# A change to a kernel

A Trainium2 kernel in Tile for eight cores. Each change is traced through the code before it is run; then its result is given, and at the end why.

## The inputs

From the reference program:

~~~python
kernel_name = 'mk_adj_preln_d4_adj_r2_de08dc'
~~~

The reference program's inputs, by name, type and shape, before any split over the cores:

~~~text
x: bfloat16 [8, 1024, 256]
adj: bfloat16 [1024, 1024]
L0_gnn_weight: bfloat16 [256, 256]
L0_gnn_bias: bfloat16 [256]
L1_gnn_weight: bfloat16 [256, 256]
L1_gnn_bias: bfloat16 [256]
L2_gnn_w_qkv: bfloat16 [256, 768]
L2_gnn_w_proj: bfloat16 [256, 256]
L2_gnn_b_proj: bfloat16 [256]
L2_gnn_ln_gamma: bfloat16 [256]
L2_gnn_ln_beta: bfloat16 [256]
L3_gnn_Wq: bfloat16 [256, 256]
L3_gnn_bq: bfloat16 [256]
L3_gnn_Wk: bfloat16 [256, 256]
L3_gnn_bk: bfloat16 [256]
L3_gnn_Wv: bfloat16 [256, 256]
L3_gnn_bv: bfloat16 [256]
L3_gnn_Wo: bfloat16 [256, 256]
L3_gnn_bo: bfloat16 [256]
~~~

## The kernel

This version passes the check below.

~~~python
from concourse import mybir
import concourse.bass as bass
from concourse.masks import make_identity
F32 = mybir.dt.float32
BF = mybir.dt.bfloat16
AF = mybir.ActivationFunctionType
ALU = mybir.AluOpType
AX = mybir.AxisListType
NT = 8
H2 = 512
SCALE = 32.0 ** -0.5
LAG = 3
def input_shard_spec():
    return {"x": (("core_a", "core_b", "hbm"), None, None)}
def kernel(tc, ins, outs):
    nc = tc.nc
    with (
        tc.sbuf_pool(name="c", bufs=1) as c,
        tc.sbuf_pool(name="w", bufs=2) as w,
        tc.sbuf_pool(name="pp", bufs=3) as pp,
        tc.psum_pool(name="ps", bufs=3) as ps,
        tc.psum_pool(name="po", bufs=1) as po,
    ):
        nc.scalar.preload_act_table_set("natural_log_exp_and_others")
        def const(shape, dt, name, tag=None, bufs=1):
            return c.tile(shape, dt, name=name, tag=tag or name, bufs=bufs)
        x_bf = const([128, NT, 256], BF, "x_bf")
        nc.sync.dma_start(out=x_bf[:], in_=ins["x"][0].rearrange("(p t) d -> p t d", t=NT))
        adj = const([128, NT, 1024], BF, "adj", "A")
        adj_src = ins["adj"][:, :].rearrange("(p t) m -> p t m", t=NT)
        for t in range(NT):
            (nc.scalar if t % 2 == 0 else nc.sync).dma_start(out=adj[:, t, :], in_=adj_src[:, t, :])
        ident = const([128, 128], BF, "ident")
        make_identity(nc, ident[:])
        ones = const([128, 128], BF, "ones")
        nc.gpsimd.memset(ones[:], 1.0)
        zeros = const([128, 512], BF, "zeros")
        nc.vector.memset(zeros[:], 0.0)
        eps = const([128, 1], F32, "eps")
        nc.gpsimd.memset(eps[:], 1e-5)
        def load_w(name, ncols):
            t_ = const([128, 2, ncols], BF, "W" + name)
            nc.sync.dma_start(out=t_[:], in_=ins[name][:, :].rearrange("(k p) o -> p k o", p=128))
            return t_
        def load_bc(name):
            t_ = const([128, 256], BF, "B" + name)
            nc.sync.dma_start(out=t_[:], in_=ins[name][:].unsqueeze(0).broadcast_to([128, 256]))
            return t_
        def load_row(name):
            t_ = const([1, 256], BF, "R" + name)
            nc.sync.dma_start(out=t_[:], in_=ins[name][:].unsqueeze(0))
            return t_
        def load_col(name):
            t_ = const([128, 2], BF, "C" + name)
            nc.sync.dma_start(out=t_[:], in_=ins[name][:].rearrange("(k p) -> p k", p=128))
            f_ = const([128, 2], F32, "F" + name)
            nc.gpsimd.tensor_copy(f_[:], t_[:])
            return f_
        W0 = load_w("L0_gnn_weight", 256)
        b0 = load_row("L0_gnn_bias")
        W1 = load_w("L1_gnn_weight", 256)
        b1 = load_bc("L1_gnn_bias")
        Wqkv = load_w("L2_gnn_w_qkv", 768)
        Wp = load_w("L2_gnn_w_proj", 256)
        bp = load_row("L2_gnn_b_proj")
        gam = load_bc("L2_gnn_ln_gamma")
        bet = load_bc("L2_gnn_ln_beta")
        Wq = load_w("L3_gnn_Wq", 256)
        Wk = load_w("L3_gnn_Wk", 256)
        Wv = load_w("L3_gnn_Wv", 256)
        Wo = load_w("L3_gnn_Wo", 256)
        bq = load_col("L3_gnn_bq")
        bk = load_col("L3_gnn_bk")
        bv = load_row("L3_gnn_bv")
        bo = load_row("L3_gnn_bo")
        def psum(dt=F32):
            return ps.tile([128, 2, 512 if dt == F32 else 1024], dt, name="S", tag="S")
        def ln_coeffs(srcs, tag, rowscale=None):
            n = len(srcs)
            st = w.tile([128, n, 6], F32, name="st" + tag)
            mv = w.tile([128, n, 2], F32, name="mv" + tag)
            for i in range(n):
                nc.vector.bn_stats(st[:, i, :], srcs[i])
            for i in range(n):
                nc.vector.bn_aggr(mv[:, i, :], st[:, i, :])
            rs = w.tile([128, n], F32, name="rs" + tag)
            nc.scalar.activation(rs[:], mv[:, :, 1], AF.Ln, bias=eps[:])
            nc.scalar.activation(rs[:], rs[:], AF.Exp, scale=-0.5)
            if rowscale is not None:
                nc.vector.tensor_tensor(rs[:], rs[:], rowscale, op=ALU.mult)
            nb = w.tile([128, n], F32, name="nb" + tag)
            nc.vector.scalar_tensor_tensor(nb[:], mv[:, :, 0], -1.0, rs[:], op0=ALU.mult, op1=ALU.mult)
            return rs, nb
        def ln_relu(src, dst, hf, rowscale=None, steady=False):
            ts = range(hf * 4, hf * 4 + 4)
            rs, nb = ln_coeffs([src[:, t, :] for t in ts], "h", None if rowscale is None else rowscale[:, hf * 4 : hf * 4 + 4])
            for i, t in enumerate(ts):
                sc, bi = rs[:, i : i + 1], nb[:, i : i + 1]
                if steady:
                    eng = nc.gpsimd if i % 2 else nc.vector
                    eng.tensor_scalar(dst[:, t, :], src[:, t, :], sc, bi, op0=ALU.mult, op1=ALU.add)
                elif i % 2 == 0:
                    nc.scalar.activation(dst[:, t, :], src[:, t, :], AF.Relu, scale=sc, bias=bi)
                else:
                    nc.vector.tensor_scalar(dst[:, t, :], src[:, t, :], sc, bi, op0=ALU.mult, op1=ALU.add)
                    nc.vector.tensor_scalar(dst[:, t, :], dst[:, t, :], 0.0, None, op0=ALU.max)
        evac_i = [0]
        def evac(dst, src, both=True):
            evac_i[0] += 1
            if both and evac_i[0] % 2:
                nc.scalar.activation(dst, src, AF.Copy)
            else:
                nc.vector.tensor_copy(dst, src)
        h0 = const([128, NT, 256], BF, "h0", "hh", 2)
        adjT = const([128, NT, 1024], BF, "adjT")
        deg = const([128, NT], F32, "deg")
        maskT = const([128, NT, 1024], BF, "maskT", "M")
        amx = const([128, NT], F32, "amx")
        ET = const([128, NT, 1024], BF, "ET")
        x1 = const([128, NT, 256], F32, "x1", "xx", 2)
        x1b = x1
        h1 = const([128, NT, 256], BF, "h1", "hh", 2)
        x2 = const([128, NT, 256], F32, "x2", "xx", 2)
        x2b = x2
        rdeg = const([128, NT], F32, "rdeg")
        dpos = const([128, NT], F32, "dpos")
        def transpose_adj(t0):
            tp = psum(BF)
            for a in range(2):
                blk = adj[:, t0 + a, :].rearrange("p (q s) -> p s q", s=NT)
                for s in range(NT):
                    nc.tensor.transpose(tp[:, a, s * 128 : (s + 1) * 128], blk[:, s, :], ident[:])
            return tp
        def adj_evac(t0, tp):
            for a in range(2):
                t = t0 + a
                dst, src = adjT[:, :, t * 128 : (t + 1) * 128], tp[:, a, :].rearrange("p (s q) -> p s q", s=NT)
                if a == 0:
                    nc.scalar.activation(dst, src, AF.Copy)
                else:
                    nc.vector.tensor_copy(dst, src)
        def degree(t):
            junk = w.tile([128, 1024], BF, name="junk", tag="df")
            nc.scalar.activation(junk[:], adj[:, t, :], AF.Copy, accum_out=deg[:, t : t + 1])
        def row_max():
            n = 512
            src = adj
            while n >= 64:
                nc.vector.tensor_tensor(ET[:, :, 0:n], src[:, :, 0:n], src[:, :, n : 2 * n], op=ALU.max)
                src = ET
                n //= 2
            nc.vector.reduce_max(amx[:].unsqueeze(2), ET[:, :, 0:64], axis=AX.X)
        def mask_rows(t):
            nc.vector.tensor_scalar(maskT[:, t, :], adjT[:, t, :], 0.0, None, op0=ALU.not_equal)
        def e_diff(t):
            nc.vector.tensor_scalar(adj[:, t, :], adj[:, t, :], amx[:, t : t + 1], None, op0=ALU.subtract)
        def e_rows(t):
            tp = po.tile([128, 1024], BF, name="O" if t % 2 else "Z")
            blk = adj[:, t, :].rearrange("p (q s) -> p s q", s=NT)
            for s in range(NT):
                nc.tensor.transpose(tp[:, s * 128 : (s + 1) * 128], blk[:, s, :], ident[:])
            nc.scalar.activation(ET[:, :, t * 128 : (t + 1) * 128], tp[:].rearrange("p (s q) -> p s q", s=NT), AF.Exp, scale=1e9)
        def y_mm(yp, h, nh, ms, ds=(0, 1)):
            for d in ds:
                for m in ms:
                    nc.tensor.matmul(
                        yp[:, d, :], lhsT=h[:, m, d * 128 : (d + 1) * 128], rhs=adjT[:, m, nh * H2 : (nh + 1) * H2],
                        start=(m == 0), stop=(m == NT - 1),
                    )
        def y_evac(yp, act=False):
            yT = w.tile([128, 2, 512], BF, name="yT")
            if act:
                nc.scalar.activation(yT[:, 0, :], yp[:, 0, :], AF.Copy)
            else:
                nc.vector.tensor_copy(yT[:, 0, :], yp[:, 0, :])
            nc.scalar.activation(yT[:, 1, :], yp[:, 1, :], AF.Copy)
            return yT
        def gconv_z(yT, W, nh, brow):
            zp = psum()
            for i in range(4):
                o_ = zp[:, i // 2, (i % 2) * 256 : (i % 2 + 1) * 256]
                for d in range(2):
                    nc.tensor.matmul(o_, lhsT=yT[:, d, i * 128 : (i + 1) * 128], rhs=W[:, d, :], start=(d == 0), stop=(d == 1 and brow is None))
                if brow is not None:
                    nc.tensor.matmul(o_, lhsT=ones[0:1, :], rhs=brow[0:1, :], start=False, stop=True)
            return zp
        def fin0(nh, zp):
            for a in range(2):
                t = nh * 4 + a * 2
                nc.vector.tensor_tensor(
                    x1[:, t : t + 2, :].rearrange("p t d -> p (t d)"), zp[:, a, :], x_bf[:, t : t + 2, :].rearrange("p t d -> p (t d)"), op=ALU.add
                )
        def fin1(nh, zp):
            for i in range(4):
                t = nh * 4 + i
                nc.vector.scalar_tensor_tensor(
                    x2[:, t, :], zp[:, i // 2, (i % 2) * 256 : (i % 2 + 1) * 256], rdeg[:, t : t + 1], x1b[:, t, :], op0=ALU.mult, op1=ALU.add
                )
        def ln1(hf):
            ln_relu(x1, h1, hf, rowscale=rdeg)
            for t in range(hf * 4, hf * 4 + 4):
                nc.gpsimd.tensor_tensor(x1b[:, t, :], x1[:, t, :], b1[:], op=ALU.add)
        def qkv(hbuf, T, nh, wq, wk, wv, cols, bvrow, relu, both):
            hT, QT, KT, V = T
            ns = slice(nh * H2, (nh + 1) * H2)
            def do_t():
                tp = psum(BF)
                for d in range(2):
                    for i in range(4):
                        nc.tensor.transpose(tp[:, d, i * 128 : (i + 1) * 128], hbuf[:, nh * 4 + i, d * 128 : (d + 1) * 128], ident[:])
                for d in range(2):
                    if relu:
                        nc.vector.tensor_scalar(hT[:, d, ns], tp[:, d, 0:512], 0.0, None, op0=ALU.max)
                    else:
                        evac(hT[:, d, ns], tp[:, d, 0:512], both)
            def do_qk(dst, wt, bi):
                qp = psum()
                for g in range(2):
                    for d in range(2):
                        nc.tensor.matmul(qp[:, g, :], lhsT=wt(d)[:, g * 128 : (g + 1) * 128], rhs=hT[:, d, ns], start=(d == 0), stop=(d == 1))
                    if cols is None:
                        evac(dst[:, g, ns], qp[:, g, :], both)
                    else:
                        nc.vector.tensor_scalar(dst[:, g, ns], qp[:, g, :], cols[bi][:, g : g + 1], None, op0=ALU.add)
            def do_v():
                vp = psum()
                for i in range(4):
                    t = nh * 4 + i
                    o_ = vp[:, i // 2, (i % 2) * 256 : (i % 2 + 1) * 256]
                    for d in range(2):
                        nc.tensor.matmul(o_, lhsT=hT[:, d, t * 128 : (t + 1) * 128], rhs=wv(d), start=(d == 0), stop=(d == 1 and bvrow is None))
                    if bvrow is not None:
                        nc.tensor.matmul(o_, lhsT=ones[0:1, :], rhs=bvrow[0:1, :], start=False, stop=True)
                for a in range(2):
                    evac(V[:, nh * 4 + a * 2 : nh * 4 + a * 2 + 2, :].rearrange("p t d -> p (t d)"), vp[:, a, :], both)
            return [do_t, lambda: do_qk(KT, wk, 1), lambda: do_qk(QT, wq, 0), do_v]
        def qkv_tiles(tag):
            return (
                const([128, 2, 1024], BF, "hT" + tag, "hT", 1), const([128, 2, 1024], BF, "QT" + tag, "QT", 2),
                const([128, 2, 1024], BF, "KT" + tag, "KT", 2), const([128, NT, 256], BF, "V" + tag, "V", 2),
            )
        h2 = const([128, NT, 256], BF, "h2", "hh", 2)
        T2 = qkv_tiles("2")
        side = []
        unit_i = [0]
        def qkv2(hf):
            return qkv(h2, T2, hf, lambda d: Wqkv[:, d, 0:256], lambda d: Wqkv[:, d, 256:512], lambda d: Wqkv[:, d, 512:768], None, None, False, True)
        ET_ = mybir.EngineType
        with tc.manual_schedule(engines={ET_.PE, ET_.DVE, ET_.Activation}):
            warm = psum()
            for i in range(8):
                nc.tensor.matmul(warm[:, i % 2, :], lhsT=ones[:], rhs=zeros[:], start=True, stop=True)
            tps = [transpose_adj(0)]
            ln_relu(x_bf, h0, 0)
            adj_evac(0, tps[0])
            tps.append(transpose_adj(2))
            ln_relu(x_bf, h0, 1)
            adj_evac(2, tps[1])
            for t in (4, 6):
                adj_evac(t, transpose_adj(t))
            for t in range(5):
                degree(t)
            yp0, yp1 = psum(), psum()
            y_mm(yp0, h0, 0, range(8))
            row_max()
            yT0 = y_evac(yp0)
            y_mm(yp1, h0, 1, range(8), (0,))
            for t in range(5, 8):
                degree(t)
            zp0 = gconv_z(yT0, W0, 0, b0)
            nc.vector.tensor_scalar(dpos[:], deg[:], 0.0, None, op0=ALU.is_gt)
            nc.vector.tensor_scalar(rdeg[:], deg[:], 1e-18, None, op0=ALU.max)
            nc.scalar.activation(rdeg[:], rdeg[:], AF.Ln)
            nc.scalar.activation(rdeg[:], rdeg[:], AF.Exp, scale=-0.5)
            nc.vector.tensor_tensor(rdeg[:], rdeg[:], dpos[:], op=ALU.mult)
            for t in range(0, 4):
                e_diff(t)
            fin0(0, zp0)
            y_mm(yp1, h0, 1, range(8), (1,))
            yT1 = y_evac(yp1, True)
            ln1(0)
            zp1 = gconv_z(yT1, W0, 1, b0)
            e_rows(0)
            yps = [psum(), psum()]
            for nh in range(2):
                y_mm(yps[nh], h1, nh, range(4))
            fin0(1, zp1)
            ln1(1)
            y_mm(yps[0], h1, 0, range(4, 8))
            y_mm(yps[1], h1, 1, range(4, 8))
            for t in range(4, NT):
                e_diff(t)
            e_rows(1)
            for t in range(NT):
                mask_rows(t)
            yT0 = y_evac(yps[0])
            zp0 = gconv_z(yT0, W1, 0, None)
            yT1 = y_evac(yps[1], True)
            fin1(0, zp0)
            zp1 = gconv_z(yT1, W1, 1, None)
            ln_relu(x2, h2, 0)
            fin1(1, zp1)
            for t in range(2, NT):
                e_rows(t)
            fs = qkv2(0)
            fs[0]()
            fs[1]()
            fs[2]()
            ln_relu(x2, h2, 1)
            fs[3]()
        for i, f in enumerate(qkv2(1)):
            side.append((1 + 2 * i, f))
        for t in range(NT):
            nc.gpsimd.tensor_tensor(x2b[:, t, :], x2[:, t, :], bet[:], op=ALU.add)
        x3 = const([128, NT, 256], F32, "x3", "xx", 2)
        h3 = const([128, NT, 256], BF, "h3", "hh", 2)
        T3 = qkv_tiles("3")
        def proj(OT, Wt, brow, nt):
            op_ = psum()
            res = []
            for i in range(nt):
                o_ = op_[:, i // 2, (i % 2) * 256 : (i % 2 + 1) * 256]
                for g in range(2):
                    nc.tensor.matmul(o_, lhsT=OT[:, g, i * 128 : (i + 1) * 128], rhs=Wt[:, g, :], start=(g == 0), stop=False)
                nc.tensor.matmul(o_, lhsT=ones[0:1, :], rhs=brow[0:1, :], start=False, stop=True)
                res.append(o_)
            return res
        def tail2(t0, nt, OT):
            u0 = unit_i[0]
            side.append((u0 + 3, lambda: tail2_a(t0, nt, OT)))
            fs = qkv(h3, T3, t0 // 4, lambda d: Wq[:, d, :], lambda d: Wk[:, d, :], lambda d: Wv[:, d, :], (bq, bk), bv, True, False)
            for i, f in enumerate(fs):
                side.append((u0 + 10 + i, f))
        def tail2_a(t0, nt, OT):
            hf = t0 // 4
            ops = proj(OT, Wp, bp, nt)
            rs, nb = ln_coeffs(ops, "t")
            s1 = w.tile([128, 4, 256], F32, name="s1", bufs=1)
            u = w.tile([128, 4, 256], BF, name="u", bufs=1)
            for i in range(nt):
                nc.vector.tensor_scalar(u[:, i, :], ops[i], rs[:, i : i + 1], nb[:, i : i + 1], op0=ALU.mult, op1=ALU.add)
                nc.vector.tensor_tensor(s1[:, i, :], ops[i], x2b[:, t0 + i, :], op=ALU.add)
                eng = nc.gpsimd if i % 2 else nc.vector
                eng.tensor_tensor(u[:, i, :], u[:, i, :], gam[:], op=ALU.mult)
                eng.tensor_tensor(x3[:, t0 + i, :], s1[:, i, :], u[:, i, :], op=ALU.add)
            ln_relu(x3, h3, hf, steady=True)
        everyB = []
        def tail3(t0, nt, OT):
            side.append((unit_i[0] + 3, lambda: tail3_a(t0, nt, OT)))
        def tail3_a(t0, nt, OT):
            ops = proj(OT, Wo, bo, nt)
            mine = w.tile([128, nt, 256], BF, name="mine%d" % nt)
            for i in range(nt):
                nc.vector.tensor_tensor(mine[:, i, :], ops[i], x3[:, t0 + i, :], op=ALU.add)
            if t0 == 0:
                every = const([128, 8, nt * 256], BF, "everyA", "A")
            else:
                if t0 == 4:
                    everyB.append(const([128, 2, 8, 512], BF, "everyB", "M"))
                every = everyB[0][:, t0 // 2 - 2]
            with tc.collective(replica_groups=[list(range(8))], shared_outs=[every[:]], sems=1) as cc:
                (recv,) = cc.sems
                cc.remote_dma_broadcast_einops(
                    every[:], mine[:].rearrange("p a b -> p (a b)"), remote_sem=recv, repeat="R p f -> S p R f"
                )
                cc.wait_inc(recv, 16, acquire=[every[:]])
            dst = outs[0][:, :, :].rearrange("r (p t) d -> p r t d", t=NT)
            for r in range(8):
                (nc.sync if r % 2 else nc.scalar).dma_start(
                    out=dst[:, r, t0 : t0 + nt, :].rearrange("p t d -> p (t d)"), in_=every[:, r, :],
                )
        class Pass:
            def __init__(self, T, mask, tail, t0, nt, g, shared):
                self.__dict__.update(locals())
                self.cnt = 0
                self.O = None
        backlog = []
        def emit_exp(ps_, kts, hp):
            hT, QT, KT, V = ps_.T
            q0, nq = ps_.t0 * 128, ps_.nt * 128
            g = ps_.g
            S = psum()
            for jj in range(2):
                j = hp * 2 + jj
                sl = slice(32 * j, 32 * j + 32)
                for ki, kt in enumerate(kts):
                    nc.tensor.matmul(
                        S[:, jj, ki * nq : (ki + 1) * nq], lhsT=KT[sl, g, kt * 128 : (kt + 1) * 128], rhs=QT[sl, g, q0 : q0 + nq],
                        start=True, stop=True,
                    )
            P = pp.tile([128, 2, 512], BF, name="P")
            nc.scalar.activation(P[:], S[:], AF.Exp, scale=SCALE)
            PM = pp.tile([128, 2, 512], BF, name="PM", bufs=14)
            if len(kts) == 1:
                mk = ps_.mask[:, kts[0], q0 : q0 + nq].unsqueeze(1).broadcast_to([128, 2, nq])
                nc.vector.tensor_tensor(PM[:], P[:], mk, op=ALU.mult)
            else:
                mk = ps_.mask[:, kts[0] : kts[-1] + 1, q0 : q0 + nq]
                for jj in range(2):
                    nc.vector.tensor_tensor(
                        PM[:, jj, :].rearrange("p (k q) -> p k q", k=len(kts)), P[:, jj, :].rearrange("p (k q) -> p k q", k=len(kts)),
                        mk, op=ALU.mult,
                    )
            return PM
        def emit_pv(ps_, kts, PMs):
            hT, QT, KT, V = ps_.T
            nq = ps_.nt * 128
            if ps_.O is None:
                ps_.O = po.tile([128, 512], F32, name="O")
                ps_.Z = po.tile([128, 512], F32, name="Z")
            for ki, kt in enumerate(kts):
                for dst, is_o in ((ps_.O, True), (ps_.Z, False)):
                    for j in range(4):
                        hh = ps_.g * 4 + j
                        sl = slice(32 * j, 32 * j + 32)
                        nc.tensor.matmul(
                            dst[sl, 0:nq], lhsT=V[:, kt, hh * 32 : hh * 32 + 32] if is_o else ones[:, 0:32],
                            rhs=PMs[j // 2][:, j % 2, ki * nq : (ki + 1) * nq],
                            start=(ps_.cnt == 0), stop=(ps_.cnt == NT - 1),
                        )
                ps_.cnt += 1
            if ps_.cnt == NT:
                nb_ = nq // 32
                zt = w.tile([128, 512], F32, name="zt", bufs=1)
                rzs = w.tile([128, 16], F32, name="rzs")
                rz = w.tile([128, 512], F32, name="rz")
                nc.vector.transpose(zt[:, 0:nq], ps_.Z[:, 0:nq])
                nc.vector.reciprocal(rzs[:, 0:nb_], zt[:, 0:nq].rearrange("p (b r) -> p b r", r=32)[:, :, 0])
                nc.vector.transpose(rz[:, 0:nq], rzs[:, 0:nb_].unsqueeze(2).broadcast_to([128, nb_, 32]))
                OT = ps_.shared
                nc.vector.tensor_tensor(OT[:, ps_.g, 0:nq], ps_.O[:, 0:nq], rz[:, 0:nq], op=ALU.mult)
                if ps_.g == 1:
                    ps_.tail(ps_.t0, ps_.nt, OT)
        def mk_pair(T, mask, tail, t0, nt):
            OT = w.tile([128, 2, 512], BF, name="OT")
            return [Pass(T, mask, tail, t0, nt, g, OT) for g in range(2)]
        units = []
        def add(ps_, kt_groups):
            for kts in kt_groups:
                units.append((ps_, kts))
        full = [[k] for k in range(8)]
        pairs = [[k, k + 1] for k in range(0, 8, 2)]
        a0, a1 = mk_pair(T2, maskT, tail2, 0, 4)
        add(a0, full[:4]); add(a1, full[:4]); add(a0, full[4:]); add(a1, full[4:])
        a0, a1 = mk_pair(T2, maskT, tail2, 4, 4)
        add(a0, full); add(a1, full)
        a0, a1 = mk_pair(T3, ET, tail3, 0, 4)
        add(a0, full[:4]); add(a1, full[:4]); add(a0, full[4:]); add(a1, full[4:])
        for t0 in (4, 6):
            a0, a1 = mk_pair(T3, ET, tail3, t0, 2)
            add(a0, pairs); add(a1, pairs)
        active = [None]
        step_i = [0]
        hold = [0]
        def drain(limit, most):
            for _ in range(most):
                sel = None
                for i, (ps_, kts, PMs, st) in enumerate(backlog):
                    if active[0] is ps_ or (active[0] is None and step_i[0] >= hold[0]):
                        sel = i
                        break
                if sel is None or backlog[sel][3] > step_i[0] - limit:
                    return False
                ps_, kts, PMs, st = backlog.pop(sel)
                active[0] = ps_
                emit_pv(ps_, kts, PMs)
                if ps_.cnt == NT:
                    active[0] = None
                    hold[0] = step_i[0] + 2
            return True
        def run_side(upto):
            while side and min(s_[0] for s_ in side) <= upto:
                i = min(range(len(side)), key=lambda k: side[k][0])
                side.pop(i)[1]()
        with tc.manual_schedule(engines={mybir.EngineType.PE}):
            for ps_, kts in units:
                PMs = []
                for hp in range(2):
                    run_side(unit_i[0])
                    PMs.append(emit_exp(ps_, kts, hp))
                    unit_i[0] += 1
                backlog.append((ps_, kts, PMs, step_i[0]))
                drain(2, 2)
                step_i[0] += 1
            while backlog:
                hold[0] = 0
                step_i[0] += 8
                drain(0, 1)
            run_side(1 << 30)
~~~

## The check

Each version is built for the chip and then run in the instruction-level simulator with its race detector on. The run must end, and the outputs must be finite and agree with the reference within bounds. A version can fail by a data race, a semaphore race, a deadlock, NaN or inf, wrong values, a read of memory that it has not written, or a refusal by the build. The simulator fills memory that was never written with NaN and refuses most reads of bytes that still belong to an earlier tile. Tile gives a tile its slot at its first write; tiles of one tag take their slots in the order in which the code first writes them, while other ready work may be reordered; a deadlock over slots is found when the kernel is built. The race detector takes semaphore waits and drains, with what follows from them, as order. Queue order serves between TensorE's matmuls and transposes, except in the row-tile case below; on another engine it does not order a compute instruction's write after an earlier compute instruction's read, whatever the distance. It also counts as data races, when nothing orders them, two engines on one PSUM bank and 32-partition quadrant, reads included; two matmuls from different row tiles of one tiling mode into one bank and quadrant; and two Pool instructions in which different Q7 cores both read or both write the same 16 partitions, the cores being counted from each operand's start partition. A wait on an engine's compute instruction covers its earlier compute instructions. Most reads of SBUF or PSUM bytes last written under another tensor's name are refused, padding included.

## Change 1, to the kernel above

~~~diff
--- before.py
+++ after.py
@@ -38,6 +38,8 @@
         nc.vector.memset(zeros[:], 0.0)
         eps = const([128, 1], F32, "eps")
         nc.gpsimd.memset(eps[:], 1e-5)
+        mhalf = const([128, 4], F32, "mhalf")
+        nc.gpsimd.memset(mhalf[:], -0.5)
         def load_w(name, ncols):
             t_ = const([128, 2, ncols], BF, "W" + name)
             nc.sync.dma_start(out=t_[:], in_=ins[name][:, :].rearrange("(k p) o -> p k o", p=128))
@@ -200,39 +202,40 @@
             ln_relu(x1, h1, hf, rowscale=rdeg)
             for t in range(hf * 4, hf * 4 + 4):
                 nc.gpsimd.tensor_tensor(x1b[:, t, :], x1[:, t, :], b1[:], op=ALU.add)
-        def qkv(hbuf, T, nh, wq, wk, wv, cols, bvrow, relu, both):
+        def qkv(hbuf, T, t0, nt, wq, wk, wv, cols, bvrow, relu, both):
             hT, QT, KT, V = T
-            ns = slice(nh * H2, (nh + 1) * H2)
+            n = nt * 128
+            ns = slice(t0 * 128, t0 * 128 + n)
             def do_t():
                 tp = psum(BF)
                 for d in range(2):
-                    for i in range(4):
-                        nc.tensor.transpose(tp[:, d, i * 128 : (i + 1) * 128], hbuf[:, nh * 4 + i, d * 128 : (d + 1) * 128], ident[:])
+                    for i in range(nt):
+                        nc.tensor.transpose(tp[:, d, i * 128 : (i + 1) * 128], hbuf[:, t0 + i, d * 128 : (d + 1) * 128], ident[:])
                 for d in range(2):
                     if relu:
-                        nc.vector.tensor_scalar(hT[:, d, ns], tp[:, d, 0:512], 0.0, None, op0=ALU.max)
+                        nc.vector.tensor_scalar(hT[:, d, ns], tp[:, d, 0:n], 0.0, None, op0=ALU.max)
                     else:
-                        evac(hT[:, d, ns], tp[:, d, 0:512], both)
+                        evac(hT[:, d, ns], tp[:, d, 0:n], both)
             def do_qk(dst, wt, bi):
                 qp = psum()
                 for g in range(2):
                     for d in range(2):
-                        nc.tensor.matmul(qp[:, g, :], lhsT=wt(d)[:, g * 128 : (g + 1) * 128], rhs=hT[:, d, ns], start=(d == 0), stop=(d == 1))
+                        nc.tensor.matmul(qp[:, g, 0:n], lhsT=wt(d)[:, g * 128 : (g + 1) * 128], rhs=hT[:, d, ns], start=(d == 0), stop=(d == 1))
                     if cols is None:
-                        evac(dst[:, g, ns], qp[:, g, :], both)
+                        evac(dst[:, g, ns], qp[:, g, 0:n], both)
                     else:
-                        nc.vector.tensor_scalar(dst[:, g, ns], qp[:, g, :], cols[bi][:, g : g + 1], None, op0=ALU.add)
+                        nc.vector.tensor_scalar(dst[:, g, ns], qp[:, g, 0:n], cols[bi][:, g : g + 1], None, op0=ALU.add)
             def do_v():
                 vp = psum()
-                for i in range(4):
-                    t = nh * 4 + i
+                for i in range(nt):
+                    t = t0 + i
                     o_ = vp[:, i // 2, (i % 2) * 256 : (i % 2 + 1) * 256]
                     for d in range(2):
                         nc.tensor.matmul(o_, lhsT=hT[:, d, t * 128 : (t + 1) * 128], rhs=wv(d), start=(d == 0), stop=(d == 1 and bvrow is None))
                     if bvrow is not None:
                         nc.tensor.matmul(o_, lhsT=ones[0:1, :], rhs=bvrow[0:1, :], start=False, stop=True)
-                for a in range(2):
-                    evac(V[:, nh * 4 + a * 2 : nh * 4 + a * 2 + 2, :].rearrange("p t d -> p (t d)"), vp[:, a, :], both)
+                for a in range(nt // 2):
+                    evac(V[:, t0 + a * 2 : t0 + a * 2 + 2, :].rearrange("p t d -> p (t d)"), vp[:, a, :], both)
             return [do_t, lambda: do_qk(KT, wk, 1), lambda: do_qk(QT, wq, 0), do_v]
         def qkv_tiles(tag):
             return (
@@ -244,7 +247,7 @@
         side = []
         unit_i = [0]
         def qkv2(hf):
-            return qkv(h2, T2, hf, lambda d: Wqkv[:, d, 0:256], lambda d: Wqkv[:, d, 256:512], lambda d: Wqkv[:, d, 512:768], None, None, False, True)
+            return qkv(h2, T2, hf * 4, 4, lambda d: Wqkv[:, d, 0:256], lambda d: Wqkv[:, d, 256:512], lambda d: Wqkv[:, d, 512:768], None, None, False, hf == 0)
         ET_ = mybir.EngineType
         with tc.manual_schedule(engines={ET_.PE, ET_.DVE, ET_.Activation}):
             warm = psum()
@@ -309,7 +312,7 @@
             ln_relu(x2, h2, 1)
             fs[3]()
         for i, f in enumerate(qkv2(1)):
-            side.append((1 + 2 * i, f))
+            side.append((4 + 3 * i, f))
         for t in range(NT):
             nc.gpsimd.tensor_tensor(x2b[:, t, :], x2[:, t, :], bet[:], op=ALU.add)
         x3 = const([128, NT, 256], F32, "x3", "xx", 2)
@@ -317,41 +320,71 @@
         T3 = qkv_tiles("3")
         def proj(OT, Wt, brow, nt):
             op_ = psum()
-            res = []
             for i in range(nt):
                 o_ = op_[:, i // 2, (i % 2) * 256 : (i % 2 + 1) * 256]
                 for g in range(2):
                     nc.tensor.matmul(o_, lhsT=OT[:, g, i * 128 : (i + 1) * 128], rhs=Wt[:, g, :], start=(g == 0), stop=False)
                 nc.tensor.matmul(o_, lhsT=ones[0:1, :], rhs=brow[0:1, :], start=False, stop=True)
-                res.append(o_)
-            return res
+            return [op_]
+        def later(*steps):
+            u = unit_i[0]
+            for du, f in steps:
+                u += du
+                side.append((u, f))
+        def ln_stats(srcs, tag):
+            n = len(srcs)
+            st = w.tile([128, n, 6], F32, name="st" + tag)
+            mv = w.tile([128, n, 2], F32, name="mv" + tag)
+            for i in range(n):
+                nc.vector.bn_stats(st[:, i, :], srcs[i])
+            for i in range(n):
+                nc.vector.bn_aggr(mv[:, i, :], st[:, i, :])
+            rs = w.tile([128, n], F32, name="rs" + tag)
+            nc.gpsimd.tensor_scalar(rs[:], mv[:, :, 1], 1e-5, None, op0=ALU.add)
+            nc.gpsimd.tensor_tensor(rs[:], rs[:], mhalf[:, 0:n], op=ALU.pow)
+            return mv, rs
+        def ln_bias(mv, rs, tag):
+            nb = w.tile([128, mv.shape[1]], F32, name="nb" + tag)
+            nc.vector.scalar_tensor_tensor(nb[:], mv[:, :, 0], -1.0, rs[:], op0=ALU.mult, op1=ALU.mult)
+            return nb
         def tail2(t0, nt, OT):
-            u0 = unit_i[0]
-            side.append((u0 + 3, lambda: tail2_a(t0, nt, OT)))
-            fs = qkv(h3, T3, t0 // 4, lambda d: Wq[:, d, :], lambda d: Wk[:, d, :], lambda d: Wv[:, d, :], (bq, bk), bv, True, False)
-            for i, f in enumerate(fs):
-                side.append((u0 + 10 + i, f))
-        def tail2_a(t0, nt, OT):
-            hf = t0 // 4
-            ops = proj(OT, Wp, bp, nt)
-            rs, nb = ln_coeffs(ops, "t")
-            s1 = w.tile([128, 4, 256], F32, name="s1", bufs=1)
-            u = w.tile([128, 4, 256], BF, name="u", bufs=1)
-            for i in range(nt):
-                nc.vector.tensor_scalar(u[:, i, :], ops[i], rs[:, i : i + 1], nb[:, i : i + 1], op0=ALU.mult, op1=ALU.add)
-                nc.vector.tensor_tensor(s1[:, i, :], ops[i], x2b[:, t0 + i, :], op=ALU.add)
-                eng = nc.gpsimd if i % 2 else nc.vector
-                eng.tensor_tensor(u[:, i, :], u[:, i, :], gam[:], op=ALU.mult)
-                eng.tensor_tensor(x3[:, t0 + i, :], s1[:, i, :], u[:, i, :], op=ALU.add)
-            ln_relu(x3, h3, hf, steady=True)
+            k = {}
+            tag = "t%d" % nt
+            def p0():
+                ops = proj(OT, Wp, bp, nt)
+                o = w.tile([128, nt, 256], BF, name="o" + tag, bufs=1)
+                for a in range(nt // 2):
+                    nc.vector.tensor_copy(o[:, 2 * a : 2 * a + 2, :].rearrange("p t d -> p (t d)"), ops[0][:, a, :])
+                k["mv"], k["rs"] = ln_stats([o[:, i, :] for i in range(nt)], tag)
+                s1 = w.tile([128, nt, 256], F32, name="s" + tag, bufs=1)
+                for i in range(nt):
+                    nc.gpsimd.tensor_tensor(s1[:, i, :], o[:, i, :], x2b[:, t0 + i, :], op=ALU.add)
+                k["o"], k["s1"] = o, s1
+            def p1():
+                o, s1, rs = k["o"], k["s1"], k["rs"]
+                nb = ln_bias(k["mv"], rs, tag)
+                for i in range(nt):
+                    nc.vector.tensor_scalar(o[:, i, :], o[:, i, :], rs[:, i : i + 1], nb[:, i : i + 1], op0=ALU.mult, op1=ALU.add)
+                nc.vector.tensor_tensor(o[:], o[:], gam[:].unsqueeze(1).broadcast_to([128, nt, 256]), op=ALU.mult)
+                nc.vector.tensor_tensor(x3[:, t0 : t0 + nt, :], s1[:], o[:], op=ALU.add)
+                k["mv"], k["rs"] = ln_stats([x3[:, t0 + i, :] for i in range(nt)], tag)
+            def p2():
+                rs = k["rs"]
+                nb = ln_bias(k["mv"], rs, tag)
+                for i in range(nt):
+                    eng = nc.gpsimd if i % 2 else nc.vector
+                    eng.tensor_scalar(h3[:, t0 + i, :], x3[:, t0 + i, :], rs[:, i : i + 1], nb[:, i : i + 1], op0=ALU.mult, op1=ALU.add)
+            fs = qkv(h3, T3, t0, nt, lambda d: Wq[:, d, :], lambda d: Wk[:, d, :], lambda d: Wv[:, d, :], (bq, bk), bv, True, False)
+            later((3, p0), (4, p1), (4, p2), (3, fs[0]), (1, fs[1]), (1, fs[2]), (1, fs[3]))
         everyB = []
         def tail3(t0, nt, OT):
-            side.append((unit_i[0] + 3, lambda: tail3_a(t0, nt, OT)))
+            later((3, lambda: tail3_a(t0, nt, OT)))
         def tail3_a(t0, nt, OT):
             ops = proj(OT, Wo, bo, nt)
             mine = w.tile([128, nt, 256], BF, name="mine%d" % nt)
-            for i in range(nt):
-                nc.vector.tensor_tensor(mine[:, i, :], ops[i], x3[:, t0 + i, :], op=ALU.add)
+            for a in range(nt // 2):
+                nc.vector.tensor_tensor(mine[:, 2 * a : 2 * a + 2, :].rearrange("p t d -> p (t d)"), ops[0][:, a, :],
+                    x3[:, t0 + 2 * a : t0 + 2 * a + 2, :].rearrange("p t d -> p (t d)"), op=ALU.add)
             if t0 == 0:
                 every = const([128, 8, nt * 256], BF, "everyA", "A")
             else:
@@ -390,17 +423,13 @@
                     )
             P = pp.tile([128, 2, 512], BF, name="P")
             nc.scalar.activation(P[:], S[:], AF.Exp, scale=SCALE)
-            PM = pp.tile([128, 2, 512], BF, name="PM", bufs=14)
-            if len(kts) == 1:
-                mk = ps_.mask[:, kts[0], q0 : q0 + nq].unsqueeze(1).broadcast_to([128, 2, nq])
-                nc.vector.tensor_tensor(PM[:], P[:], mk, op=ALU.mult)
-            else:
-                mk = ps_.mask[:, kts[0] : kts[-1] + 1, q0 : q0 + nq]
-                for jj in range(2):
-                    nc.vector.tensor_tensor(
-                        PM[:, jj, :].rearrange("p (k q) -> p k q", k=len(kts)), P[:, jj, :].rearrange("p (k q) -> p k q", k=len(kts)),
-                        mk, op=ALU.mult,
-                    )
+            PM = pp.tile([128, 2, 512], BF, name="PM", bufs=16)
+            eng = nc.gpsimd if unit_i[0] % 4 == 2 else nc.vector
+            nk = len(kts)
+            mk = ps_.mask[:, kts[0] : kts[-1] + 1, q0 : q0 + nq].unsqueeze(1).broadcast_to([128, 2, nk, nq])
+            eng.tensor_tensor(
+                PM[:].rearrange("p a (k q) -> p a k q", k=nk), P[:].rearrange("p a (k q) -> p a k q", k=nk), mk, op=ALU.mult
+            )
             return PM
         def emit_pv(ps_, kts, PMs):
             hT, QT, KT, V = ps_.T
@@ -442,8 +471,9 @@
         pairs = [[k, k + 1] for k in range(0, 8, 2)]
         a0, a1 = mk_pair(T2, maskT, tail2, 0, 4)
         add(a0, full[:4]); add(a1, full[:4]); add(a0, full[4:]); add(a1, full[4:])
-        a0, a1 = mk_pair(T2, maskT, tail2, 4, 4)
-        add(a0, full); add(a1, full)
+        for t0 in (4, 6):
+            a0, a1 = mk_pair(T2, maskT, tail2, t0, 2)
+            add(a0, pairs); add(a1, pairs)
         a0, a1 = mk_pair(T3, ET, tail3, 0, 4)
         add(a0, full[:4]); add(a1, full[:4]); add(a0, full[4:]); add(a1, full[4:])
         for t0 in (4, 6):
@@ -472,7 +502,7 @@
             while side and min(s_[0] for s_ in side) <= upto:
                 i = min(range(len(side)), key=lambda k: side[k][0])
                 side.pop(i)[1]()
-        with tc.manual_schedule(engines={mybir.EngineType.PE}):
+        with tc.manual_schedule(engines={ET_.PE, ET_.DVE, ET_.Activation, ET_.Pool}):
             for ps_, kts in units:
                 PMs = []
                 for hp in range(2):
@@ -480,7 +510,7 @@
                     PMs.append(emit_exp(ps_, kts, hp))
                     unit_i[0] += 1
                 backlog.append((ps_, kts, PMs, step_i[0]))
-                drain(2, 2)
+                drain(3, 2)
                 step_i[0] += 1
             while backlog:
                 hold[0] = 0
~~~

### Trace

1. Hunks in order.
 - `mhalf` is a new [128,4] F32 constant, filled with -0.5 on Pool.
 - `qkv` takes `t0, nt` in place of `nh`; slices become `t0*128 : t0*128+n`.
 - `qkv2` passes `hf * 4, 4` and sets `both` to `hf == 0`.
 - The `qkv2(1)` side entries move to units 4, 7, 10, 13.
 - `proj` returns the whole PSUM tile. `later`, `ln_stats` and `ln_bias` are new, and `tail2` becomes p0, p1, p2 plus four qkv steps at cumulative offsets. `tail3_a` works per pair of tiles.
 - `emit_exp` uses one masked multiply, on Pool when `unit_i[0] % 4 == 2`; PM goes from 14 to 16 buffers.
 - T2's second half splits into t0=4 and t0=6 with `pairs`.
 - The manual schedule covers PE, DVE, ACT and Pool; `drain(2, 2)` becomes `drain(3, 2)`.

2. `mhalf` and `ln_stats`. `mhalf[:, 0:n]` has n = 4 or 2, inside four columns, and is written under its own name at the start. `nc.gpsimd.tensor_scalar(rs[:], mv[:, :, 1], ...)` reads SBUF only. `o` is an SBUF copy of the projection, so Pool's `s1` add does not touch PSUM either, which the Trainium skill forbids. Whether Pool accepts `ALU.pow` the skill does not say; the lines show no conflict.

3. Space, as PM grows by 4096 bytes.
 - Pool c: 4096 + 16384 (A) + 512 (ident, ones) + 1024 + 64 (eps, mhalf) + 10240 (W) + 1536 (B) + 2048 (R) + 128 (C, F) + 8192 (hh) + 16384 (adjT) + 128 + 32768 (maskT, ET) + 16384 (xx) + 28672 (hT, QT, KT, V) = 138560.
 - Pool w: 384 (h statistics) + 4096 + 4096 + 4096 (df, yT, OT) + 2048 + 128 + 4096 (zt, rzs, rz) + 6144 (mine4, mine2) + 3072 (ot4, ot2) + 6144 (st4, st2) + 704 (tail statistics) = 35008.
 - Pool pp: 6144 + 32768 = 38912.
 - The total is 212480, against about 208 KiB = 212992. It fits by a few hundred bytes. Tags `st4` (the sum tile) and `stt4` (statistics) do not collide.

4. `qkv2(1)` at later units. K of tokens 4–7 is written at unit 7. Its first reader is kt=4 of pass A0, at step 8, units 16 and 17. V is written at unit 13; its first PV for kt=4 is emitted at step 11 or later, when unit_i is 24. Both writes come first.

5. The masked multiply. The view `p a (k q)` gives [128,2,nk,nq], and the mask broadcasts over `a`. For nk=1, nq=512 and for nk=2, nq=256 the shapes agree. P, PM and the masks are all in SBUF, so Pool may read them.

6. Order of draining, by hand. Passes by step: A0 0–3 and 8–11, A1 4–7 and 12–15, B0 16–19, B1 20–23, C0 24–27, C1 28–31. The T3 passes follow: D0 32–35, D1 36–39, D0 40–43, D1 44–47. Limit 3 means an entry may go only at step st+3 or later.
 - A0 drains at steps 3–6 and 11–14, finishes at 14, and sets hold to 16.
 - A1 drains two per step at 16–19. `tail2(0)` runs with unit_i = 40.
 - B0 finishes at step 22, B1 at 26: `tail2(4)` runs with unit_i = 54.
 - C0 goes at 28, 29, 30; hold is 32. C1 goes at 32 (st 28, 29), 33 (st 30) and 34 (st 31).
 - `tail2(6)` therefore runs in the drain of step 34, with unit_i = 70. It cannot be earlier, because st 31 needs step 34.

7. PM slots. At step 16 the waiting A1 entries hold 16 PMs and two more are emitted before the drain. Is this a cycle? DVE waits at the 17th PM for the PV of st 4. PE needs only S slots (three) to emit both S products of step 16, ACT frees them into P (three), and PE then reaches that PV. No side entry falls between units 32 and 34. The old numbers (14 buffers, 16 needed at step 15) overshoot by the same two. The wait resolves through PE.

8. Side offsets: `later((3, p0), (4, p1), (4, p2), (3, fs[0]), (1, fs[1]), (1, fs[2]), (1, fs[3]))`. K, which is `fs[1]`, lands at u+15.
 - t0=0, u=40: K at 55, Q at 56. First T3 read is at unit 64. In time.
 - t0=4, u=54: K of tiles 4 and 5 at 69. Their first read is at step 40, unit 80. In time.
 - t0=6, u=70: p0 73, p1 77, p2 81, fs[0] 84, K 85, Q 86, V 87.

9. When is K of tiles 6 and 7 first read? D0's `full[4:]` gives kt=4 at step 40, kt=5 at 41, kt=6 at step 42. Step 42 emits at units 84 (hp=0) and 85 (hp=1). At unit 84 `run_side(unit_i[0])` runs entries with key ≤ 84: `fs[0]`, which writes hT only. K's entry has key 85 and stays in `side`. Then `emit_exp` emits `lhsT=KT[sl, g, kt * 128 : (kt + 1) * 128]` with kt=6, g=0, partitions 0–63: columns 768–895 of KT3.

10. Does another line write those bytes before? KT3 is the second tile of tag "KT" with two buffers, so it does not reuse T2's slot. Its writers are only `do_qk(KT, wk, 1)` with `ns` 0:512, 512:768 and 768:1024. The third is emitted one unit too late. Program order is what dependency tracking follows, so the later write becomes a write after this read, not a producer for it. PE's fixed order also keeps the read ahead of the K matmuls. In the old code u was 68 and K of tiles 4–7 came at 79, before unit 80; that margin is gone.

11. Remaining places. V3 for tile 6 is at unit 87, while its PV waits for a drain at step 45 or later, so V is in time. Q of tokens 6 and 7 is first used by the last T3 passes, far later. `ot2` and `st2` with one buffer are used by p0/p1 at 57/61 and again at 73/77, in order. `tail3_a` with `ops[0][:, a, :]` matches [128,512] on both sides.

12. Ranking. The read of KT3 columns 768–895 at unit 84, before any write, is certain in every schedule since emission order fixes it. Its values would be the NaN fill, so NaN in S would be a consequence; the first event is the unwritten read itself. Space and PM slots close. The forecast is a failure by a read of never-written memory.

Verdict before the run: it reads memory that it has not written, or goes out of bounds (chance of passing: 4 in 100).

### Result

The version read memory that it had not written, or went out of bounds.

~~~text
concourse.bass_interp.WorkerFailure: Worker process crashed during simulation: 1 (exit code 1), 2 (exit code 1), 3 (exit code 1), 4 (exit code 1), 5 (exit code 1), 6 (exit code 1), 7 (exit code 1), 8 (exit code 1)
Worker 1 raised RuntimeError: Attempt to read data for sbuf tensor KT3_718 (id: 88) accessed memory that's uninitialized
(The other workers' errors are in this exception's `raised`, and on stderr.)
~~~

## Trying a fix

Step 9 found it. `KT3_718` is the name in the uninitialized read of worker 1; workers 1 to 8 all failed. The message gives no columns. K must be written by unit 84, fourteen after 70, so one unit comes off the gap before `fs[0]`.

~~~diff
--- before.py
+++ after.py
@@ -376,5 +376,5 @@
                     eng.tensor_scalar(h3[:, t0 + i, :], x3[:, t0 + i, :], rs[:, i : i + 1], nb[:, i : i + 1], op0=ALU.mult, op1=ALU.add)
             fs = qkv(h3, T3, t0, nt, lambda d: Wq[:, d, :], lambda d: Wk[:, d, :], lambda d: Wv[:, d, :], (bq, bk), bv, True, False)
-            later((3, p0), (4, p1), (4, p2), (3, fs[0]), (1, fs[1]), (1, fs[2]), (1, fs[3]))
+            later((3, p0), (4, p1), (4, p2), (2, fs[0]), (1, fs[1]), (1, fs[2]), (1, fs[3]))
         everyB = []
         def tail3(t0, nt, OT):
~~~

For t0=6 the steps now fall at 83, 84, 85 and 86. `run_side(84)` emits K before `emit_exp` reads kt=6; kt=7 follows at 86. The other halves only move earlier, still after p2. No tile is added, so the few hundred spare bytes stay, and D holds at most 16 PMs around these units. The remaining risk is a race or wrong value that the crash hid. Chance of passing: 87 in 100.

The patched version passed the check.

The run confirms that K one unit earlier removes the unwritten read and that no race, deadlock or wrong value hid behind it; the patched version was not run on a chip. The patch cures the fault and keeps every part of the change. It gives up one unit between p2 and `fs[0]` in all three tails, though only t0=6 needed it. K for t0=6 has no unit to spare.

## Why change 1 failed

Tile tracks dependencies in the order in which the code emits the instructions, so a write emitted after a read cannot feed it. `run_side` releases steps by unit number alone and does not ask what a pass is about to read. Before the change the tail came at unit 68 and K of tiles 4–7 at 79, ahead of kt=4 at unit 80.

A chip would be harmed too (not run): the scores would use whatever bytes lay there, by the emission order in the code.

The trace in hindsight. Steps 6, 9 and 10 decided it, and they hold: the unit of the last tail, the two keys, and the absence of another writer. The patched version passed with only the gap before `fs[0]` changed, which bears out that count.

The pass also settles that the space fitted, that `ALU.pow` on Pool was accepted, and that the PM wait of step 7 is no build-time deadlock. That the first bad read is at kt=6 rests on the code; the message names only the tensor.

To carry over. When a change splits passes or alters drain limits and side-step offsets, recount in units when each slice of a late-filled tile is written and first read, slice by slice; Tile will not move a write ahead of a read emitted earlier.
